# A change to a kernel

A Trainium2 kernel in raw Bass. Each change is traced through the code before it is run; then its result is given, and at the end why.

## The inputs

From the reference program:

~~~python
kernel_name = 'mk_prb_d4_jaxref_r8_629be7'
~~~

The reference program's inputs, by name, type and shape:

~~~text
L0_attn_x: float32 [4, 256, 512]
L0_attn_wq: float32 [512, 512]
L0_attn_wk: float32 [512, 512]
L0_attn_wv: float32 [512, 512]
L0_attn_wo: float32 [512, 512]
L0_ffn_gate_qweight: int32 [64, 1376]
L0_ffn_gate_scales: float32 [4, 1376]
L0_ffn_gate_qzeros: int32 [4, 172]
L0_ffn_gate_g_idx: int32 [512]
L0_ffn_up_qweight: int32 [64, 1376]
L0_ffn_up_scales: float32 [4, 1376]
L0_ffn_up_qzeros: int32 [4, 172]
L0_ffn_up_g_idx: int32 [512]
L0_ffn_down_qweight: int32 [172, 512]
L0_ffn_down_scales: float32 [10, 512]
L0_ffn_down_qzeros: int32 [10, 64]
L0_ffn_down_g_idx: int32 [1376]
L1_attn_w_qkv: float32 [768, 512]
L1_attn_b_qkv: float32 [768]
L1_attn_w_o: float32 [512, 512]
L1_attn_b_o: float32 [512]
L1_ffn_W_gate: float32 [1376, 512]
L1_ffn_W_up: float32 [1376, 512]
L1_ffn_W_down: float32 [512, 1376]
L2_attn_Wq: float32 [512, 4096]
L2_attn_bq: float32 [4096]
L2_attn_Wk: float32 [512, 4096]
L2_attn_bk: float32 [4096]
L2_attn_Wv: float32 [512, 4096]
L2_attn_bv: float32 [4096]
L2_attn_Wo: float32 [4096, 512]
L2_attn_bo: float32 [512]
L2_attn_gq: float32 [4096]
L2_attn_gk: float32 [4096]
L2_ffn_w1: float32 [1376, 512]
L2_ffn_w3: float32 [1376, 512]
L2_ffn_w2: float32 [512, 1376]
L2_ffn_lora_A1: float32 [16, 512]
L2_ffn_lora_B1: float32 [1376, 16]
L2_ffn_lora_A3: float32 [16, 512]
L2_ffn_lora_B3: float32 [1376, 16]
L2_ffn_lora_A2: float32 [16, 1376]
L2_ffn_lora_B2: float32 [512, 16]
L3_attn_wq_w: float32 [512, 512]
L3_attn_wq_b: float32 [512]
L3_attn_wk_w: float32 [16, 512]
L3_attn_wk_b: float32 [16]
L3_attn_wv_w: float32 [16, 512]
L3_attn_wv_b: float32 [16]
L3_attn_wo_w: float32 [512, 512]
L3_attn_wo_b: float32 [512]
L3_ffn_w1: float32 [1792, 512]
L3_ffn_w1_scale: float32 [14, 4]
L3_ffn_w3: float32 [1792, 512]
L3_ffn_w3_scale: float32 [14, 4]
L3_ffn_w2: float32 [512, 1792]
L3_ffn_w2_scale: float32 [4, 14]
~~~

## The kernel

This version passes the check below. Parts that the changes do not touch are left out, as marked.

~~~python
from contextlib import ExitStack
import numpy as np
import concourse.bass as bass
from concourse import mybir
P = 128
BATCH, SEQ, D = 4, 256, 512
TOK = BATCH * SEQ
HALF = 512
NH = TOK // HALF
KT = D // P
SLOTS = 4
HEADS, HD = 32, 16
# ... lines 13 to 19 left out
GROUPS_UP, GROUPS_DOWN = 4, 10
# ... lines 21 to 81 left out
def build(nc, t, out):
    ctx = ExitStack()
    with ctx:
# ... lines 85 to 256 left out
        STAGES = ["start", "up0", "down0", "in0", "prep0", "att0", "wo0",
                  "up1", "down1", "in1", "prep1", "att1", "wo1",
                  "up2", "down2", "qk2", "rms2", "att2",
# ... lines 260 to 287 left out
        def before(i, n):
            return max(i - n + 1, 0) if isinstance(i, int) else i - n + 1
        def sp_slot(sp, s, i):
            if isinstance(i, int) and i < SLOTS or s.mode == "direct":
                sp.wait_ge(lo.sem, s.lo0 + before(i, SLOTS))
            elif s.mode == "dequant":
                sp.wait_ge(centred.sem, s.cen0 + before(i, SLOTS))
            else:
                sp.wait_ge(turned.sem, s.turned0 + before(i, SLOTS))
# ... lines 297 to 300 left out
        def pe_turn(pe, s, i, j, views, adapter=None):
# ... lines 302 to 305 left out
            pe.wait_ge(lo.sem, s.lo0 + before(i, 2))
# ... lines 307 to 314 left out
        def pe_spread(pe, s, i, j, g, hots, tables, first, kts, cols):
            pe.wait_ge(dequant.sem, s.deq0 + before(i, 2))
            for k, (kt, rows) in enumerate(kts):
                for b, table in zip((turn_bank[j % 2], bank[6 + j % 2]), tables):
# ... lines 319 to 322 left out
        def dve_dequant(dve, s, i, j, parts):
# ... lines 324 to 330 left out
            dve.wait_ge(lo.sem, s.lo0 + before(i, 2))
# ... lines 332 to 346 left out
        def act_hi(act, s, i, j, parts):
            if s.mode == "direct":
                act.wait_ge(loaded[j].sem, loaded_count(s, i, j))
                act.wait_ge(used.sem, s.used0 + before(i, SLOTS))
# ... lines 351 to 388 left out
        def sp_start(sp):
# ... lines 390 to 396 left out
            for tables in (tables_gate, tables_up, tables_down):
                g = tables.rows
                get(tables_in, tables.hots[g, tables.first:tables.first + tables.n_in].bitcast(I32), t[f"L0_ffn_{tables.name}_g_idx"]
                    .rearrange("(o k) -> o k", o=1).broadcast_to([g.stop - g.start, tables.n_in]))
                get(tables_in, packed[g, 0:tables.width // PACK], t[f"L0_ffn_{tables.name}_qzeros"])
                get(tables_in, tables.scales[g, 0:tables.width], t[f"L0_ffn_{tables.name}_scales"])
# ... lines 403 to 417 left out
                        t[f"L3_attn_{name}_b"].rearrange("(d o) -> d o", o=1))
            get(bias3[:, QC + 2:], t["L3_attn_wo_b"].rearrange("(c d) -> d c", d=P))
            for n, name in enumerate(("bq", "bk", "bv", "gq", "gk")):
                get(cols2[:, n, :], t[f"L2_attn_{name}"].rearrange("(h d) -> d h", d=P))
            get(bo2[:, :], t["L2_attn_bo"].rearrange("(c d) -> d c", d=P))
            for n, name in enumerate(("w1", "w3")):
                get(wscale[:, n, :, :], t[f"L3_ffn_{name}_scale"].rearrange("(o n) k -> o n k", o=1)
                    .broadcast_to([P, F14, KT]))
            get(wscale2[:, :, :], t["L3_ffn_w2_scale"].rearrange("(o n) k -> o n k", o=1)
                .broadcast_to([P, KT, F14]))
        def pe_start(pe, s):
            pe.wait_ge(cst_in.sem, cst_in.count)
            pe.wait_ge(x_in.sem, x_in.count)
            for half in range(NH):
                for k in range(KT):
                    n = KT * half + k
                    if n >= 2:
                        pe.wait_ge(out_read.sem, s.out0 + n - 1)
                    for j in range(4):
                        mm = nc.tensor.transpose(turn_bank[n % 2][:, j * P:(j + 1) * P],
                                                 x_nat[:, 4 * half + j, k * P:(k + 1) * P], ident)
                    mm.then_inc(step_a.sem, 1)
        def dve_start(dve):
            nc.vector.memset(eps[:, 0:1], LN_EPS)
            nc.vector.memset(eps[:, 1:2], RMS_EPS)
            for x in (hot, zero, scale):
                ins = nc.vector.memset(x[:, :], 0.0)
            ins.then_inc(cleared.sem, 1)
            dve.wait_ge(cst_in.sem, cst_in.count)
            dve.wait_ge(tables_in.sem, tables_in.count)
            dve_tables(dve, tables_gate)
        def act_start(act, s):
            act.wait_ge(cst_in.sem, cst_in.count)
            nc.scalar.activation(ident16[:, :], ident, ACT.Copy)
            nc.scalar.activation(mask16[:, :], cst[:, C_MASK:C_MASK + P], ACT.Copy)
            for half in range(NH):
                for k in range(KT):
                    n = KT * half + k
                    act.wait_ge(step_a.sem, s.a0 + n + 1)
                    nc.scalar.activation(xT[:, k, at(half)], turn_bank[n % 2][:, :], ACT.Copy).then_inc(out_read.sem, 1)
        def plan_start():
            s = Stage()
            s.out0, s.a0 = out_read.reserve(KT * NH), step_a.reserve(KT * NH)
            return s
        def pe_end(pe, s):
            for n in range(TOK // P):
                if n >= 2:
                    pe.wait_ge(out_read.sem, s.out0 + n - 1)
                for k in range(KT):
                    mm = nc.tensor.transpose(turn_bank[n % 2][:, k * P:(k + 1) * P],
                                             xT[:, k, n * P:(n + 1) * P], ident)
                mm.then_inc(step_a.sem, 1)
        def dve_end(dve, s):
            for n in range(TOK // P):
                dve.wait_ge(step_a.sem, s.a0 + n + 1)
                nc.vector.tensor_copy(x_nat[:, n, :], turn_bank[n % 2][:, :]).then_inc(out_read.sem, 1)
        def sp_end(sp, s):
            for n in range(TOK // P):
                sp.wait_ge(out_read.sem, s.out0 + n + 1)
                sp.dma_start(out_rows[:, n, :], x_nat[:, n, :]).then_inc(io.sem, 16)
            sp.wait_ge(io.sem, io.count + 16 * (TOK // P))
        def plan_end():
            s = Stage()
            s.out0, s.a0 = out_read.reserve(TOK // P), step_a.reserve(TOK // P)
            return s
        def plan_norm():
            s = Stage()
            s.a0, s.b0, s.c0, s.d0, s.e0 = (x.reserve(n) for x, n in (
                (step_a, 2 * NH), (step_b, NH * KT), (step_c, NH * (KT + 1)), (step_d, NH * (KT + 1)), (step_e, NH * KT)))
            s.xn0 = [x.reserve(KT) for x in xn_done]
            return s
        TILES = [(half, k) for half in range(NH) for k in range(KT)]
        def pe_norm(pe, s):
            mean = cst[:, C_MEAN:C_MEAN + P]
            for half in range(NH):
                for k in range(KT):
                    mm = nc.tensor.matmul(acc[0][half][:, :], mean, xT[:, k, at(half)], start=k == 0, stop=k == KT - 1)
                mm.then_inc(step_a.sem, 1)
            for n, (half, k) in enumerate(TILES):
                pe.wait_ge(step_c.sem, s.c0 + n + 1)
# ... lines 498 to 510 stand in the diff
                dve.wait_ge(step_d.sem, s.d0 + (KT + 1) * half + 1)
                for k in range(KT):
# ... lines 513 to 518 stand in the diff
                eng.wait_ge(step_e.sem, s.e0 + KT * half + k + 1)
# ... lines 520 to 526 stand in the diff
            for half in range(NH):
# ... lines 528 to 533 stand in the diff
        def pool_norm(pool, s):
            low_norm(pool, s, 1)
        def plan_up(width, mode, dmas, gate, up, h, sgf, spread=None, adapters=False, scales=None):
            nf = -(-width // P)
            s = plan_chunks(2 * nf, mode, dmas)
            s.nf, s.width, s.gate, s.up, s.h, s.sg, s.hf = nf, width, gate, up, h, sgf[:, 0], sgf[:, 1]
            s.spread, s.adapters, s.scales = spread, adapters, scales
            s.half00 = half0.reserve(2 * nf)
            s.gate0, s.up0 = gate_read.reserve(2 * nf), up_read.reserve(2 * nf)
            s.hhi0, s.hlo0 = h_hi_done.reserve(2 * nf), h_lo_done.reserve(2 * nf)
            s.rounds, s.tail = nf // 2, nf % 2
            return s
        def up_rounds(eng, s, ahead, work, opening, lead=LEAD):
            def step(i, j, at_h, more):
                if more:
                    ahead(i + lead, (j + lead) % SLOTS, at_h + (j + lead) // 2)
                work(i, j, at_h + j // 2)
            def body(it):
                for j in range(SLOTS):
                    step(4 * it + j, j, 2 * it, True)
            if opening:
                for j in range(lead):
                    ahead(j, j % SLOTS, j // 2)
                return
            rounds = s.rounds - (1 if lead <= LEAD else 2)
            loop(eng, rounds, body)
            for i in range(4 * rounds, s.n):
                step(i, i % SLOTS, i // 4 * 2, i + lead < s.n)
        def up_cols(s, ft):
            if isinstance(ft, int):
                return slice(ft * P, min((ft + 1) * P, s.width))
            return bass.ds(ft * P, P)
        def sp_up(sp, s, opening=False):
            def load(i, j, ft):
                sp_slot(sp, s, i)
                w = (s.gate, s.up)[j % 2]
                if s.mode == "dequant":
                    cols = up_cols(s, ft)
                    n = cols.stop - cols.start if isinstance(cols, slice) else P
                    words = P // PACK
                    v = nat[:, j, :].bitcast(I32).rearrange("p (k c) -> p k c", c=P)
                    for x in range(PACK):
                        sp.dma_start(v[x:P:PACK, :, 0:n], w.rearrange("(k r) c -> r k c", r=words)[:, :, cols])\
                          .then_inc(loaded[j].sem, 16)
                else:
                    rows = up_cols(s, ft)
                    n = rows.stop - rows.start if isinstance(rows, slice) else P
                    sp.dma_start(nat[0:n, j, :], w[rows, :]).then_inc(loaded[j].sem, 16)
            up_rounds(sp, s, load, lambda i, j, ft: None, opening, LEAD_LOAD)
        def pe_up(pe, s, opening=False):
            def ahead(i, j, ft):
                if s.mode == "dequant":
                    pe_spread(pe, s, i, j, slice(0, P), hot, (zero, scale), D * (j % 2), [(k, P) for k in range(KT)],
                              up_cols(s, ft))
                else:
                    adapter = None
                    if s.adapters:
                        pe.wait_ge(adapters_scaled.sem, 2)
                        adapter = ([a13[:, j % 2, k * P:(k + 1) * P] for k in range(KT)], b13[:, j % 2, bass.ds(ft * P, P)])
                    pe_turn(pe, s, i, j, [nat[:, j, k * P:(k + 1) * P] for k in range(KT)], adapter)
            def work(i, j, ft):
                pe.wait_ge((gate_read, up_read)[j % 2].sem, (s.gate0, s.up0)[j % 2] + 2 * ft)
                pe_chunk(pe, s, i, j, [P] * KT, xn, acc[j % 2], norm=s.norm if j == 0 else None)
            up_rounds(pe, s, ahead, work, opening)
        def act_up(act, s, opening=False):
            def work(i, j, ft):
                for half in range(NH):
                    if j % 2 == 0:
                        if half == 0:
                            act.wait_ge(half0.sem, s.half00 + i + 1)
                            act.wait_ge(up_read.sem, s.up0 + 2 * ft)
                        else:
                            act.wait_ge(used.sem, s.used0 + i + 1)
                        nc.scalar.activation(s.sg[:, half, :], acc[0][half][:, :], ACT.Silu).then_inc(gate_read.sem, 1)
                    else:
                        act.wait_ge(up_read.sem, s.up0 + 2 * ft + half + 1)
                        nc.scalar.activation(s.h[0][:, bass.ds(ft, 1), at(half)].rearrange("p o c -> p (o c)"),
                                             s.hf[:, half, :], ACT.Copy).then_inc(h_hi_done.sem, 1)
            up_rounds(act, s, lambda i, j, ft: act_hi(act, s, i, j, ALL), work, opening)
        def dve_up(dve, s, opening=False):
            def ahead(i, j, ft):
                if s.mode == "dequant":
                    dve_dequant(dve, s, i, j, ALL)
                dve_lo(dve, s, i, j, ALL)
            def work(i, j, ft):
                if j % 2 == 0:
                    return
                for half in range(NH):
                    if half == 0:
                        dve.wait_ge(half0.sem, s.half00 + i + 1)
                        dve.wait_ge(h_lo_done.sem, s.hlo0 + 2 * ft)
                    else:
                        dve.wait_ge(used.sem, s.used0 + i + 1)
                    dve.wait_ge(gate_read.sem, s.gate0 + 2 * ft + half + 1)
                    nc.vector.tensor_tensor(s.hf[:, half, :], s.sg[:, half, :], acc[1][half][:, :], ALU.mult)\
                      .then_inc(up_read.sem, 1)
            up_rounds(dve, s, ahead, work, opening)
        def pool_up(pool, s, opening=False):
# ... lines 632 to 649 left out
        def proj_order(s, ahead, work, opening, lead=LEAD):
# ... lines 651 to 656 left out
        def sp_proj(sp, s, opening=False):
# ... lines 658 to 662 left out
        def pe_proj(pe, s, opening=False):
# ... lines 664 to 685 left out
        def act_proj(act, s, opening=False):
# ... lines 687 to 701 left out
        def dve_proj(dve, s, opening=False):
# ... lines 703 to 727 left out
        def pool_proj(pool, s, opening=False):
# ... lines 729 to 788 left out
        def dve_tables(dve, s):
            def chain(ins):
                s.count += 1
                ins.then_inc(step_b.sem, 1)
                dve.wait_ge(step_b.sem, s.count)
            g, n_in, width = s.rows, s.n_in, s.width
            h, n = s.hots[g, s.first:s.first + n_in], s.tmp[g, 0:n_in]
            groups = g.stop - g.start
            chain(nc.vector.tensor_copy(h, h.bitcast(I32)))
            chain(nc.vector.tensor_scalar(n, h, 0.0, float(groups), ALU.is_lt, ALU.mult))
            chain(nc.vector.tensor_tensor(h, h, n, ALU.add))
            chain(nc.vector.tensor_scalar(h, h, 0.0, groups - 1.0, ALU.max, ALU.min))
            chain(nc.vector.tensor_scalar(n, h, cst[g, C_IDX:C_IDX + 1], float(-g.start), ALU.subtract, ALU.subtract))
            chain(nc.vector.tensor_scalar(h, n, 0.0, None, ALU.is_equal))
            z = s.zeros[g, 0:width]
            for x in range(PACK):
                zi = z.bitcast(I32).rearrange("p (n x) -> p n x", x=PACK)[:, :, x]
                chain(nc.vector.tensor_scalar(zi, packed[g, 0:width // PACK], 32 // PACK * x, 15,
                                              ALU.logical_shift_right, ALU.bitwise_and))
            chain(nc.vector.tensor_scalar(z, z.bitcast(I32), 1.0, None, ALU.add))
# ... lines 809 to 1188 left out
        def sp_qk2(sp, s, opening=False):
# ... lines 1190 to 1201 left out
        def pe_qk2(pe, s, opening=False):
# ... lines 1203 to 1206 left out
        def act_qk2(act, s, opening=False):
# ... lines 1208 to 1218 left out
        def dve_qk2(dve, s, opening=False):
# ... lines 1220 to 1232 left out
        def pool_qk2(pool, s, opening=False):
# ... lines 1234 to 1440 left out
        def act_att2(act, s, opening=False):
# ... lines 1442 to 1507 left out
        def dve_att2(dve, s, opening=False):
# ... lines 1509 to 1606 left out
        def dve_adapters(dve, n):
            a = (a13, a2)[n]
            v = a[:, :, :] if n == 0 else a[:, :]
            dve.wait_ge(adapters_in[n].sem, adapters_in[n].count)
            nc.vector.tensor_scalar(v, v, LORA, None, ALU.mult).then_inc(adapters_scaled.sem, 1)
# ... lines 1612 to 1657 left out
        norms = [plan_norm()]
        tables_up = plan_tables(slice(32, 32 + GROUPS_UP), "up", hot, D, D, F0, tables_gate.tmp)
# ... lines 1660 to 1666 left out
        norms.append(plan_norm())
# ... lines 1668 to 1673 left out
        norms.append(plan_norm())
        up2 = plan_up(F0, "turn", 1, t["L2_ffn_w1"], t["L2_ffn_w3"], (h2_hi, h2_lo), sgf2, adapters=True)
# ... lines 1676 to 1679 left out
        norms.append(plan_norm())
# ... lines 1681 to 1687 left out
        for n, first in enumerate((up0, up1, up2, up3)):
            first.norm = norms[n]
        block = ctx.enter_context(nc.Block())
        @block.sync
        def _(sp):
# ... lines 1693 to 1716 left out
            sp_up(sp, up2, True)
            sp_up(sp, up2)
# ... lines 1719 to 1735 left out
        def _(pe):
# ... lines 1737 to 1739 left out
            pe_norm(pe, norms[0])
            pe.wait_ge(step_b.sem, tables_up.done)
# ... lines 1742 to 1758 left out
            pe_norm(pe, norms[1])
# ... lines 1760 to 1762 left out
            pe_proj(pe, down1)
            pe_proj(pe, in1, True)
            barrier(pe, "down1")
            pe_proj(pe, in1)
            barrier(pe, "in1")
            barrier(pe, "prep1")
            pe_att(pe, att1)
            pe_proj(pe, wo1, True)
            barrier(pe, "att1")
            pe_proj(pe, wo1)
            barrier(pe, "wo1")
            pe_norm(pe, norms[2])
            pe_up(pe, up2, True)
            pe_up(pe, up2)
            pe_proj(pe, down2, True)
            barrier(pe, "up2")
            pe_proj(pe, down2)
            pe_qk2(pe, qk2, True)
            barrier(pe, "down2")
            pe_qk2(pe, qk2)
            barrier(pe, "qk2")
            pe_rms(pe, rms2)
            barrier(pe, "rms2")
            pe_att2(pe, att2)
            pe_up(pe, up3, True)
            barrier(pe, "att2")
            pe_norm(pe, norms[3])
            pe_up(pe, up3)
            pe_proj(pe, down3, True)
            barrier(pe, "up3")
            pe_proj(pe, down3)
            pe_proj(pe, in3, True)
            barrier(pe, "down3")
            pe_proj(pe, in3)
            barrier(pe, "in3")
            barrier(pe, "prep3")
            pe_att(pe, att3)
            pe_proj(pe, wo3, True)
            barrier(pe, "att3")
            pe_proj(pe, wo3)
            barrier(pe, "wo3")
            pe_end(pe, end)
            barrier(pe, "end")
        @block.scalar
        def _(act):
            act.wait_ge(begun, 1)
            act_start(act, start)
            barrier(act, "start")
            act_norm(act, norms[0])
            act_up(act, up0, True)
            act_up(act, up0)
            act_proj(act, down0, True)
            barrier(act, "up0")
            act_proj(act, down0)
            act_proj(act, in0, True)
            barrier(act, "down0")
            act_proj(act, in0)
            barrier(act, "in0")
            act_split(act, split0, split0.late)
            barrier(act, "prep0")
            act_att(act, att0)
            act_proj(act, wo0, True)
            barrier(act, "att0")
            act_proj(act, wo0)
            act.wait_ge(cols_in.sem, cols_in.count)
            act_up(act, up1, True)
            barrier(act, "wo0")
            act_norm(act, norms[1])
            act_up(act, up1)
            act_proj(act, down1, True)
            barrier(act, "up1")
            act_proj(act, down1)
            act_proj(act, in1, True)
            barrier(act, "down1")
            act_proj(act, in1)
            barrier(act, "in1")
            act_split(act, split1, split1.late)
            barrier(act, "prep1")
            act_att(act, att1)
            act_proj(act, wo1, True)
# ... lines 1843 to 1850 stand in the diff
            act_proj(act, down2)
            act_qk2(act, qk2, True)
            barrier(act, "down2")
            act_qk2(act, qk2)
            barrier(act, "qk2")
            act_rms(act, rms2)
            act_att2(act, att2, True)
            act_rms_spread(act, rms2)
            barrier(act, "rms2")
            act_att2(act, att2)
            act_up(act, up3, True)
            barrier(act, "att2")
            act_norm(act, norms[3])
            act_up(act, up3)
            act_proj(act, down3, True)
            barrier(act, "up3")
            act_proj(act, down3)
            act_proj(act, in3, True)
            barrier(act, "down3")
            act_proj(act, in3)
            barrier(act, "in3")
            act_split(act, split3, split3.late)
            barrier(act, "prep3")
            act_att(act, att3)
            act_proj(act, wo3, True)
            barrier(act, "att3")
            act_proj(act, wo3)
            barrier(act, "wo3")
            barrier(act, "end")
        @block.vector
        def _(dve):
# ... lines 1882 to 1888 stand in the diff
            dve_proj(dve, down0, True)
            barrier(dve, "up0")
            dve_proj(dve, down0)
            dve_proj(dve, in0, True)
            barrier(dve, "down0")
            dve_proj(dve, in0)
            barrier(dve, "in0")
            dve_split(dve, split0, split0.late)
            barrier(dve, "prep0")
            dve_att(dve, att0)
            dve_proj(dve, wo0, True)
            barrier(dve, "att0")
            dve_proj(dve, wo0)
            dve_up(dve, up1, True)
            barrier(dve, "wo0")
            dve_norm(dve, norms[1])
            dve_up(dve, up1)
            dve_proj(dve, down1, True)
            barrier(dve, "up1")
            dve_proj(dve, down1)
            dve_proj(dve, in1, True)
            barrier(dve, "down1")
            dve_proj(dve, in1)
            barrier(dve, "in1")
            dve_split(dve, split1, split1.late)
            barrier(dve, "prep1")
            dve_att(dve, att1)
            dve_proj(dve, wo1, True)
# ... lines 1917 to 1925 stand in the diff
            barrier(dve, "up2")
            dve_proj(dve, down2)
            dve_qk2(dve, qk2, True)
            barrier(dve, "down2")
            dve_qk2(dve, qk2)
            barrier(dve, "qk2")
            dve_rms(dve, rms2)
            dve_att2(dve, att2, True)
            dve_rms_spread(dve, rms2)
            barrier(dve, "rms2")
            dve_att2(dve, att2)
            dve_up(dve, up3, True)
            barrier(dve, "att2")
            dve_norm(dve, norms[3])
            dve_up(dve, up3)
            dve_proj(dve, down3, True)
            barrier(dve, "up3")
            dve_proj(dve, down3)
            dve_proj(dve, in3, True)
            barrier(dve, "down3")
            dve_proj(dve, in3)
            barrier(dve, "in3")
            dve_split(dve, split3, split3.late)
            barrier(dve, "prep3")
            dve_att(dve, att3)
            dve_proj(dve, wo3, True)
            barrier(dve, "att3")
            dve_proj(dve, wo3)
            barrier(dve, "wo3")
            dve_end(dve, end)
            barrier(dve, "end")
        @block.gpsimd
        def _(pool):
            for x in signals:
                pool.sem_inc(x.sem, 1)
            pool.sem_inc(begun, 1)
            barrier(pool, "start")
            pool_norm(pool, norms[0])
            pool_up(pool, up0, True)
            pool_up(pool, up0)
            barrier(pool, "up0")
            pool_proj(pool, down0)
            barrier(pool, "down0")
            pool_proj(pool, in0)
            barrier(pool, "in0")
            pool_split(pool, split0, split0.late)
            barrier(pool, "prep0")
            pool_units(pool, att0)
            barrier(pool, "att0")
            pool_proj(pool, wo0)
            barrier(pool, "wo0")
            pool_norm(pool, norms[1])
            pool_adapters(pool)
            pool_up(pool, up1)
            barrier(pool, "up1")
            pool_proj(pool, down1)
            barrier(pool, "down1")
            pool_proj(pool, in1)
            barrier(pool, "in1")
            pool_split(pool, split1, split1.late)
            barrier(pool, "prep1")
            barrier(pool, "att1")
            pool_proj(pool, wo1)
            barrier(pool, "wo1")
            pool_norm(pool, norms[2])
            pool_up(pool, up2)
            barrier(pool, "up2")
            pool_proj(pool, down2)
            barrier(pool, "down2")
            pool_qk2(pool, qk2)
            barrier(pool, "qk2")
            barrier(pool, "rms2")
            pool_att2(pool, att2)
            pool_up(pool, up3, True)
            barrier(pool, "att2")
            pool_norm(pool, norms[3])
            pool_up(pool, up3)
            pool_proj(pool, down3, True)
            barrier(pool, "up3")
            pool_proj(pool, down3)
# ... lines 2006 to 2026 left out
~~~

## The check

Each version is built for the chip and then run in the instruction-level simulator with its race detector on. The run must end, and the outputs must be finite and agree with the reference within bounds. A version can fail by a data race, a semaphore race, a deadlock, NaN or inf, wrong values, a read of memory that it has not written, or a refusal by the build. The simulator fills memory that was never written with NaN and refuses most reads of bytes that still belong to an earlier tile. The race detector takes semaphore waits and drains, with what follows from them, as order. Queue order serves between TensorE's matmuls and transposes, except in the row-tile case below; on another engine it does not order a compute instruction's write after an earlier compute instruction's read, whatever the distance. It also counts as data races, when nothing orders them, two engines on one PSUM bank and 32-partition quadrant, reads included; two matmuls from different row tiles of one tiling mode into one bank and quadrant; and two Pool instructions in which different Q7 cores both read or both write the same 16 partitions, the cores being counted from each operand's start partition. A wait on an engine's compute instruction covers its earlier compute instructions. Most reads of SBUF or PSUM bytes last written under another tensor's name are refused, padding included.

## Change 1, to the kernel above

~~~diff
--- before.py
+++ after.py
@@ -498,13 +498,13 @@
                 mm = nc.tensor.matmul(acc[1][half][:, :], mean, sq[:, k, at(half)], start=k == 0, stop=k == KT - 1)
                 if k == KT - 1:
                     mm.then_inc(step_a.sem, 1)
-        def dve_norm(dve, s, tables=None):
+        def dve_norm(dve, s, before=None, opening=None):
             for half, k in TILES:
                 dve.wait_ge(step_a.sem, s.a0 + half + 1)
                 nc.vector.tensor_tensor(cen[:, k, at(half)], xT[:, k, at(half)], acc[0][half][:, :], ALU.subtract)\
                   .then_inc(step_b.sem, 1)
-            if tables:
-                dve_tables(dve, tables)
+            if before:
+                before()
             for half in range(NH):
                 dve.wait_ge(step_c.sem, s.c0 + NH * KT + half + 1)
                 nc.vector.reciprocal(inv[:, at(half)], inv[:, at(half)]).then_inc(step_d.sem, 1)
@@ -513,6 +513,8 @@
                     nc.vector.tensor_tensor(cen[:, k, at(half)], cen[:, k, at(half)], inv[:, at(half)], ALU.mult)\
                       .then_inc(step_d.sem, 1)
                 if half == 0:
+                    if opening:
+                        opening()
                     low_norm(dve, s, half)
         def low_norm(eng, s, half):
             for k in range(KT):
@@ -520,7 +522,7 @@
                 (nc.vector, nc.gpsimd)[half].tensor_tensor(xn_lo[:, k, at(half)], cen[:, k, at(half)],
                                                            xn_hi[:, k, at(half)].bitcast(F32), ALU.subtract)\
                     .then_inc(xn_done[half].sem, 1)
-        def act_norm(act, s):
+        def act_norm(act, s, opening=None):
             for n, (half, k) in enumerate(TILES):
                 act.wait_ge(step_b.sem, s.b0 + n + 1)
                 nc.scalar.activation(sq[:, k, at(half)], cen[:, k, at(half)], ACT.Square).then_inc(step_c.sem, 1)
@@ -528,6 +530,8 @@
                 act.wait_ge(step_a.sem, s.a0 + NH + half + 1)
                 nc.scalar.activation(inv[:, at(half)], acc[1][half][:, :], ACT.Sqrt, bias=eps[:, 0:1])\
                   .then_inc(step_c.sem, 1)
+            if opening:
+                opening()
             for half, k in TILES:
                 act.wait_ge(step_d.sem, s.d0 + (KT + 1) * half + k + 2)
                 nc.scalar.activation(xn_hi[:, k, at(half)], cen[:, k, at(half)], ACT.Copy).then_inc(step_e.sem, 1)
@@ -1843,8 +1847,7 @@
             barrier(act, "att1")
             act_proj(act, wo1)
             barrier(act, "wo1")
-            act_norm(act, norms[2])
-            act_up(act, up2, True)
+            act_norm(act, norms[2], lambda: act_up(act, up2, True))
             act_up(act, up2)
             act_proj(act, down2, True)
             barrier(act, "up2")
@@ -1882,7 +1885,7 @@
             dve.wait_ge(begun, 1)
             dve_start(dve)
             barrier(dve, "start")
-            dve_norm(dve, norms[0], tables_up)
+            dve_norm(dve, norms[0], lambda: dve_tables(dve, tables_up))
             dve_up(dve, up0, True)
             dve_tables(dve, tables_down)
             dve_up(dve, up0)
@@ -1917,9 +1920,7 @@
             barrier(dve, "att1")
             dve_proj(dve, wo1)
             barrier(dve, "wo1")
-            dve_norm(dve, norms[2])
-            dve_adapters(dve, 0)
-            dve_up(dve, up2, True)
+            dve_norm(dve, norms[2], lambda: dve_adapters(dve, 0), lambda: dve_up(dve, up2, True))
             dve_adapters(dve, 1)
             dve_up(dve, up2)
             dve_proj(dve, down2, True)
~~~

### Trace

1. Hunks in order.
 - `dve_norm` takes `before` and `opening` callables instead of `tables`. `before()` runs after the eight `cen` subtractions. `opening()` runs in half 0, after the `cen` mults and ahead of `low_norm(dve, s, 0)`.
 - `act_norm` takes `opening`, run after both Sqrts and before the eight `xn_hi` copies.
 - ACT stage up2: `act_up(act, up2, True)` moves into norms[2]. It touches `turned`, the hi slots and the turn banks.
 - DVE stage up0: the same `dve_tables(dve, tables_up)`, now inside a lambda.
 - DVE stage up2: `dve_adapters(dve, 0)` (`a13`, `adapters_in[0]`, `adapters_scaled`) moves to after the subtractions. `dve_up(dve, up2, True)` (lo slots, turn banks, `lo`) moves into half 0. `dve_adapters(dve, 1)` stays after the norm.

2. Names. Does the parameter `before` break the helper `before(i, n)`? The parameter is local to `dve_norm`, whose body calls only `before()` with no argument. `dve_dequant` and its neighbours are separate functions defined in `build`, so they still find `def before(i, n)`. The lambda `lambda: dve_up(dve, up2, True)` resolves in the block function, where `dve` is the engine. `low_norm(dve, s, half)` is defined before anything calls it. The calls with no callables, norms[1] and norms[3], skip both branches and emit the old stream.

3. norms[0]. The old form called `dve_tables(dve, tables)` at the point where `before()` now stands, with `tables_up` as its argument. The emitted instructions and `step_b` counts are identical, and PE's `wait_ge(step_b.sem, tables_up.done)` is untouched. `act_norm(act, norms[0])` has no opening.

4. The new order for norms[2], by engine, with bases taken as zero:
 - PE: means, giving `step_a` 1 and 2. Then each square matmul waits `step_c` 1..8, giving `step_a` 3 and 4. Then the opening `pe_turn` calls.
 - ACT: eight Squares (`step_b` 1..8 in, `step_c` 1..8 out), Sqrt 0 (waits `step_a` 3, gives `step_c` 9), Sqrt 1 (waits 4, gives 10), opening `act_hi`, then `xn_hi` for tiles 0..7.
 - DVE: eight subtractions, adapters 0, then half 0: wait `step_c` 9, reciprocal (`step_d` 1), mults (`step_d` 2..5), opening `dve_lo`, then `low_norm` on `step_e` 1..4. Half 1: wait `step_c` 10, reciprocal (`step_d` 6), mults (7..10).
 - Pool: `low_norm` half 1 on `step_e` 5..8.

5. Can this cycle? ACT's opening needs transposes from PE. PE reaches `pe_turn` once `step_c` has 8, and ACT has issued its Squares before the opening. PE then waits `adapters_scaled.sem` at 2. Who supplies 2? Scaling adapter 0 comes before DVE's half loop and depends only on `adapters_in[0]`, whose loads are not moved by the diff. Is one DVE increment enough? In the passing program `dve_adapters(dve, 1)` follows the DVE opening. That opening needs PE's turns, and those wait on the same 2. The second DVE increment could therefore never have been what met it. The base of 1 fits `pool.sem_inc(x.sem, 1)` over `signals`. The value is reached earlier than before.

6. Chunk recycling. For i = 0 and 1, `before(i, 2)` is 0, so PE does not wait for a new lo. For i = 2, if the lead reaches it, PE needs `lo0 + 1`. DVE must be at its opening for that. It gets there after `step_c` 9, which Sqrt 0 raises ahead of ACT's opening, and the mults wait only on DVE's own `step_d` 1. Neither side of the opening waits for `step_e` or for `step_d` half 1. So PE turns, ACT makes hi, DVE makes lo, and PE advances. LEAD and the body of `dve_lo` are left out, but the mutual order of `ahead` calls on each engine is the old one.

7. After the opening: ACT copies tile 0 on `step_d` 2 and tile 3 on `step_d` 5, both issued before DVE's opening. DVE `low_norm` gets `step_e` 1..4 from them. Then DVE half 1 gives 7..10, and ACT tile 4 waits d0 + 5 + 0 + 2 = 7, tile 7 waits 10. Pool gets `step_e` 8 last. The cycle suspicion has no remaining edge.

8. Do semaphore counts mix? `step_d` and `lo` both rise on DVE but are different semaphores, and so are `step_e` and ACT's hi signal. Each keeps its single order of increments. `adapters_scaled` still rises 0 then 1 on DVE.

9. Data under the moved work. Does the interruption of half 0 leave `cen` or `inv` exposed? The mults read `inv` after the wait on the reciprocal's increment. `low_norm` reads `cen` after `step_e`, which follows ACT's wait on the mult. Half 1's `cen` writes follow ACT's Square reads through `step_c` 10, and its reciprocal follows Sqrt 1 through the same wait.

10. Could the opening's slots share storage with `cen`, `sq`, `inv` or `xn`? The allocations are left out. The printed orders for up1 and up3 run `act_up(..., True)` and `dve_up(..., True)` before `act_norm` and `dve_norm`, and their work afterwards consumes those prepared slots. Norm buffers on top of the hi/lo slots would destroy them. Up1's mode is not printed, but the slot rotation functions are common. For `a13`: the adapter bytes must survive all of norms[2] in the old order if already loaded. The new scaling waits for the same full DMA count, and PE reads `a13` only behind `adapters_scaled`. The loading code is hidden, so no more can be said.

11. PSUM. The opening uses `turn_bank[j % 2]`. The norm uses `acc[0]` and `acc[1]`. PE's opening turns still follow its norm matmuls in its own order, and they write `turn_bank`, not `acc`, so new bank sharing between PE and the norm readers does not arise. The new ACT and DVE turn-bank reads remain gated by PE's turned count and the lo handshake. The Trainium skill's PSUM page makes a collision a matter of bank and quadrant, reads included. Is ACT's turn-bank read beside DVE's read of another chunk safe? `dve_lo` needs the hi of its own chunk, and chunk i + 2 reaches that bank only after `lo0 + i + 1`. Nothing in the norm touches those banks.

12. First real work. PE chunk 0 into `acc[0]` carries `norm=s.norm`. PE has already waited `step_c` 8, which follows every DVE read of `acc[0]`. Chunk 1 overwrites `acc[1]`, read by both Sqrts. The `xn_done[0]` chain goes through ACT's `xn_hi` copies, later than the Sqrts on ACT's queue, and a wait covers earlier instructions of that engine. The inner wait of `pe_chunk` is left out, but `low_norm` still gives all `xn_done` increments. Moving `opening` earlier removes no edge here. Previously a hi or lo wait implied that the ACT and DVE norm parts were finished; now it does not, so `xn` readiness rests solely on `s.norm`. For up1 and up3 the hi/lo signals already precede the norm, and the same `norm` argument guards `xn` there.

13. Pool. `pool_norm` then `pool_up(pool, up2)` keep their place. The latter's body is hidden, but it has no opening in the old program either, so it supplied nothing to the opening turns.

14. Weighing: no cycle, count change or unordered pair turns up. The riskiest change is that hi/lo completion no longer implies completed `xn`. It is closed by `norm=s.norm if j == 0` together with `.then_inc(xn_done[half].sem, 1)`. Residual doubt lies in hidden buffer aliasing. The forecast is a pass.

Verdict before the run: it passes the check (chance of passing: 90 in 100).

### Result

The version passed the check.

## Why change 1 passed

A near version deadlocked:

~~~text
DeadlockException: Deadlock detected!
simulate(): machine quiescent with 54 timeline(s) still parked — deadlock:
  core 0 I-13752: parked on SemWait { wait: SyncWait { sync_type: semaphore, id: 115, ant_name: Some("turned"), wait_mode: sem_ge_imm, wait_value: Some(106), wait_reg: None }, receive_overhead_ns: 8 }
  core 0 I-17406: parked on SemWait { wait: SyncWait { sync_type: semaphore, id: 132, ant_name: Some("step_e"), wait_mode: sem_ge_imm, wait_value: Some(18), wait_reg: None }, receive_overhead_ns: 7 }
[cut]
~~~

From that version to this one:

~~~diff
--- before.py
+++ after.py
@@ -514,7 +514,7 @@
                       .then_inc(step_d.sem, 1)
                 if half == 0:
-                    low_norm(dve, s, half)
                     if opening:
                         opening()
+                    low_norm(dve, s, half)
         def low_norm(eng, s, half):
             for k in range(KT):
~~~

The easiest place to break was DVE's half 0 in norms[2]. ACT now runs its up2 opening before any `xn_hi` copy, and only those copies raise `step_e`. ACT's opening needs PE's turns. PE's `pe_turn` waits `lo.sem` at `s.lo0 + before(i, 2)`, which for a third chunk needs a lo that DVE makes in its own opening. The passing code puts `opening()` ahead of `low_norm(dve, s, half)`, so DVE reaches its opening without any `step_e` wait. After the subtractions, all it needs from ACT is Sqrt 0's `step_c`, which ACT issues before its own opening.

The near version ran `low_norm` first. The wait on `step_e` for 18 fits tile 0 of norms[2]: two earlier norms of 8, the 1 from `pool.sem_inc(x.sem, 1)`, and one more. That is DVE in `low_norm`. The wait on `turned` for 106 is likely ACT in its opening. The rest of the message is cut, so PE waiting on `lo` is likely too. The cycle is DVE on ACT's copy, ACT on PE's turn, PE on DVE's lo. The rule that each engine blocks in its own order, and so closes this cycle, comes from the code and the message.

On a chip. No chip run of this version is shown, and a pass in the simulator leaves that open.

The trace in hindsight. The forecast was right. Step 6 decided it: "Neither side of the opening waits for `step_e` or for `step_d` half 1" is what the near version breaks. Step 7 completed it by following the copies after the opening. Step 10 rested on left-out allocations and reasoned from up1 and up3; step 12 left `pe_chunk`'s inner wait unseen, and step 6 left LEAD and `dve_lo` unseen. The pass settles these doubts for this check: no overlap of slots and norm buffers was reported, and the `xn` wait held.

To carry over. When preparatory work is moved inside a phase on several engines, compare its place on each engine with the waits around it: here DVE's opening had to precede its first wait on a signal that ACT raises only after ACT's own opening.
